# Image-patch and text-token block with convolution, attention and expert-gated attention heads

A Trainium2 kernel in raw Bass, and a series of changes to it. Each change is traced through the code, then its result is given.

The kernel handles 16 samples in four groups of four, and its sections `first`, `loop` and `last` overlap the patch stage of one group with the later stages of another. The tensor engine fills PSUM slots (`T0` and `T1` with three banks each, and the banks of `psS`), the scalar and vector engines move the results to SBUF, the pool engine builds masked keys and bias sums, and the sync queue stores the output. Each slot has a `filled` semaphore that its readers wait for, and the tensor engine waits through `reads_before` until the readers of the previous fill are done. Most other orders go through one counting semaphore per name in `PER_GROUP`, with targets computed by `upto`; the loads and the constants have semaphores of their own. In the last attention, `c_s` makes scores, `less_max`, `numerators` and `weights` turn them into gated softmax weights in `pr`, `turn_p` transposes them, `turned` copies the result to `pT`, and `c_o` multiplies them with `c_v`.

## The inputs

The reference program's inputs, by name, type and shape:

~~~text
x: float32 [16, 3, 128, 128]
txt: float32 [16, 32, 192]
L0_tok_patch_w: float32 [192, 3, 16, 16]
L0_tok_patch_b: float32 [192]
L0_tok_ln_g: float32 [192]
L0_tok_ln_b: float32 [192]
L0_tok_qkv_w: float32 [192, 576]
L0_tok_qkv_b: float32 [576]
L0_tok_proj_w: float32 [192, 192]
L0_tok_proj_b: float32 [192]
L0_tok_ff1_w: float32 [192, 768]
L0_tok_ff1_b: float32 [768]
L0_tok_ff2_w: float32 [768, 192]
L0_tok_ff2_b: float32 [192]
L0_attn_ln1_g: float32 [192]
L0_attn_ln1_b: float32 [192]
L0_attn_in_proj_w: float32 [192, 768]
L0_attn_conv_w: float32 [384, 4]
L0_attn_conv_b: float32 [384]
L0_attn_out_proj_w: float32 [384, 192]
L0_attn_ln2_g: float32 [192]
L0_attn_ln2_b: float32 [192]
L0_attn_qkv_w: float32 [192, 576]
L0_attn_qkv_b: float32 [576]
L0_attn_attn_proj_w: float32 [192, 192]
L0_attn_attn_proj_b: float32 [192]
L0_attn_ln3_g: float32 [192]
L0_attn_ln3_b: float32 [192]
L0_attn_ffn1_w: float32 [192, 768]
L0_attn_ffn1_b: float32 [768]
L0_attn_ffn2_w: float32 [768, 192]
L0_attn_ffn2_b: float32 [192]
L0_ffn_qkv_w: float32 [192, 2304]
L0_ffn_qkv_b: float32 [2304]
L0_ffn_q_norm_w: float32 [64]
L0_ffn_q_norm_b: float32 [64]
L0_ffn_k_norm_w: float32 [64]
L0_ffn_k_norm_b: float32 [64]
L0_ffn_wg_w: float32 [192, 10]
L0_ffn_wg0_w: float32 [192, 2]
L0_ffn_wg1_w: float32 [192, 2]
L0_ffn_proj_w: float32 [768, 192]
L0_ffn_proj_b: float32 [192]
~~~

## The kernel

This version passes the check below. Parts that the changes do not touch are left out, as marked.

~~~python
from contextlib import ExitStack
import numpy as np
import concourse.bass as bass
from concourse import mybir
F32 = mybir.dt.float32
ACT = mybir.ActivationFunctionType
ALU = mybir.AluOpType
AX = mybir.AxisListType
I32 = mybir.dt.int32
B, CH, IMG, P = 16, 3, 128, 16
D, F, NH = 192, 768, 12
NI, NT = (IMG // P) ** 2, 32
N = NI + NT
GS = 4
NG = B // GS
HC = 96
TA, TB = GS * NI, GS * N
HD, HD2 = D // NH, 64
DI, KC = 2 * D, 4
TILES_A, TILES_B = TA // 128, TB // 128
KP = CH * P * P // 128
EXPERTS = NH - 2
EPS = 1e-5
ROOT_SEED, ROOT_ROUNDS = 0x5F3759DF, 3
ROOT_STEPS = 3 + 3 * ROOT_ROUNDS
# ... lines 26 to 28 left out
STEPS_TEXT = {
# ... lines 30 to 61 left out
ORDER = {section: units(text)[0] for section, text in STEPS_TEXT.items()}
FIXED_SLOT = {section: units(text)[1] for section, text in STEPS_TEXT.items()}
LAST_FILL = ("c_pr", TILES_B - 1)
SLOT_OF = {"a_em": "S", "a_x0": "S", "a_f1": "T", "a_g1": "S", "a_f2": "S", "a_h2": "S", "a_qk": "D", "a_v": "S",
# ... lines 66 to 70 left out
READ_BY = {
# ... lines 72 to 86 left out
class PsumFills:
    def __init__(self):
        self.at, self.start, self.per, self.last = {}, {}, {}, {}
        total = dict.fromkeys(("T0", "T1", "S0", "S1"), 0)
        for section in ("first", "loop", "last"):
# ... lines 92 to 95 left out
            for unit in ORDER[section]:
# ... lines 97 to 106 left out
                count[slot] += 1
                self.at[section, unit] = (slot, before, count[slot])
            self.per[section] = count
            self.last[section] = sorted(set(holder.values()))
            for s in total:
                total[s] += count[s] * (NG - 1 if section == "loop" else 1)
FILLS = PsumFills()
assert FILLS.at["loop", ("b_ht", 0)][0] != FILLS.at["loop", LAST_FILL][0] != FILLS.at["last", ("b_ht", 0)][0]
PER_GROUP = {
    "x_in": 16, "txt_in": 16, "a_emb": 1, "a_stats": 2, "a_mv": 2, "a_root": ROOT_STEPS, "a_xn": 2, "x0T": 2,
    "a_h": 6, "x1T": 2, "a_qT": 1, "a_kT": 1, "a_kB": 4, "a_vB": 1, "a_max": 2, "a_sub": 2, "a_exp": 2, "a_pT": 2,
    "a_rec": 2, "a_on": 2, "a_oT": 2, "x2T": 1, "hT": 2,
    "h_tm": 1, "ln_stats": 12, "ln_mv": 12, "ln_root": 4 * ROOT_STEPS + 1, "ln_u": 12, "y_tm": 3, "lnT": 8,
    "xpad": 1, "sz": 1, "conv": 12, "conv_act": 3, "gate": 3, "x1_tm": 3, "b_qT": 1, "b_kT": 1, "b_kB": 8,
    "b_vB": 1, "b_max": 4, "b_sub": 4, "b_exp": 4, "b_pT": 4, "b_sum": 4, "b_rec": 4, "b_w": 4, "b_oT": 4, "x2_tm": 3,
    "hx": 2, "b_h": 2, "h2_tm": 3, "h2b": 1,
    "g_step": 23, "g_exp": 1, "gates": 2, "sq": 3, "qk_raw": 3, "ss": 3, "qk_root": 3 * ROOT_STEPS,
    "qkn": 3,
    "c_qkT": 3, "c_v": 4, "c_max": 4, "c_sub": 4, "c_exp": 4, "c_pT": 4, "c_sum": 4, "c_rec": 4, "c_gr": 4,
    "c_w": 4, "c_oT": 4, "out_tm": 3, "out_dma": 16, "pad": 1,
}
def program(nc, xT, txtT, patchT, ident, peT, mask, prio, vec96, vec128, patch_b, tok_ff1, tok_ff2, tok_qkv, tok_proj,
            in_proj, out_proj, qkv, attn_proj, ffn1, ffn2, ffn2_b, cqkv, cproj, cproj_b, cgate, out):
    ctx = ExitStack()
    with ctx:
        def sb(name, shape):
            return ctx.enter_context(nc.sbuf_tensor(name, shape, F32))
        def sem(name):
            return ctx.enter_context(nc.semaphore(name))
        w_patch = sb("w_patch", [128, KP, D])
        w_ident = sb("w_ident", [128, 128])
        w_pe = sb("w_pe", [HC, 2, NI])
        w_mask = sb("w_mask", [HC, 6])
        w_prio = sb("w_prio", [N, EXPERTS])
# ... lines 141 to 187 left out
        root = sb("root", [128, 3, 2 * TILES_B])
        bT = sb("bT", [HC + 1, 2, TB])
        scratch = sb("scratch", [128, DI // 128 * GS * (N + KC - 1) + 2 * DI // 128 * TB])
        n0, n1 = DI // 128 * GS * (N + KC - 1), DI // 128 * TB
        xpad = scratch[:, 0:n0].rearrange("p (c s t) -> p c s t", c=DI // 128, s=GS)
        cv = scratch[:, n0:n0 + n1].rearrange("p (c s t) -> p c s t", c=DI // 128, s=GS)
        sz = scratch[:, n0 + n1:n0 + 2 * n1].rearrange("p (c t) -> p c t", c=DI // 128)
        qkw = 2 * NH * HD2
        sq = scratch[:, 0:qkw]
        qkn = (scratch[:, qkw:2 * qkw], x_in[:, :, :].rearrange("p j t -> p (j t)"))
        heads = sb("heads", [128, 4 * TB + GS * NH * 2 * HD])
        b_qT = heads[0:HC, 0:2 * TB].rearrange("p (c t) -> p c t", c=2)
        b_kT = heads[0:HC, 2 * TB:4 * TB].rearrange("p (c t) -> p c t", c=2)
        b_vB = heads[0:N, 4 * TB:].rearrange("p (s h d) -> p s h d", s=GS, h=NH)
        c_v = heads[0:N, 0:2 * NH * HD2].rearrange("p (b h d) -> p b h d", b=2, h=NH)
        b_kB = sb("b_kB", [128, 2 * 2 * 6 * N])
        b_kBv = b_kB[0:HC, :].rearrange("p (b c h t) -> p b c h t", b=2, c=2, h=6)
        c_oT = b_kB[:, :].rearrange("p (c t) -> p c t", c=NH * HD2 // 128)
        pr = sb("pr", [N, 2, NH * N])
        pT = sb("pT", [N, NH, N])
        smax = sb("smax", [N, 2, NH])
        psum = sb("psum", [N, 2, NH])
        rec = sb("rec", [N, 2, NH])
        gr = sb("gr", [N, 2, NH])
        b_wide = sb("b_wide", [128, F // 128 * TB])
        b_h = b_wide[:, :].rearrange("p (c t) -> p c t", t=TB)
        c_qT = b_h
        c_kB = sb("c_kB", [128, NH // 2, 2, TB])
        gsm = sb("gsm", [N, 12, GS, EXPERTS + 4])
        gates = sb("gates", [N, GS, NH])
        ss = sb("ss", [128, 2 * NH])
        qk_root = sb("qk_root", [128, 3, 2 * NH])
        ps = {"T0": ctx.enter_context(nc.psum_tensor("psT0", [128, 3, 512], F32)),
              "T1": ctx.enter_context(nc.psum_tensor("psT1", [128, 3, 512], F32))}
        psS = ctx.enter_context(nc.psum_tensor("psS", [128, 2, 512], F32))
        S = {name: sem(name) for name in PER_GROUP}
        filled = {s: sem("filled_" + s) for s in ("T0", "T1", "S0", "S1")}
        loads = {n: sem("load_" + n) for n in ("patch", "vec", "tff1", "tff2", "tqkv", "tproj", "in", "out", "qkv",
                                               "proj", "ff1", "ff2", "cqkv", "cproj", "ident")}
        n_loads = {"patch": 1, "vec": 8, "tff1": 1, "tff2": 1, "tqkv": 1, "tproj": 1, "in": 1, "out": 1, "qkv": 1,
                   "proj": 1, "ff1": 1, "ff2": 1, "cqkv": 1, "cproj": 2, "ident": 1}
        s_set = sem("constants_set")
        s_mean = sem("weight_mean")
        s_centred = sem("weight_centred")
        AHEAD = ("out_tm",)
        class Where:
            def __init__(self, section, step, group_a, group_b):
                self.section, self.step, self.a, self.b = section, step, group_a, group_b
        def upto(name, group, k=None):
            return (group + (name in AHEAD)) * PER_GROUP[name] + (PER_GROUP[name] if k is None else k)
        def slot(w, unit):
            s = FILLS.at[w.section, unit][0]
            if s[0] == "T":
                return ps[s]
            return psS[:, :, :] if SLOT_OF[unit[0]] == "D" else psS[:, int(s[1]), :]
        def reads(w, units):
            most = {}
            for unit in units:
                for name, k in READ_BY[unit[0]](unit[1]):
                    most[name] = (max(k, most[name][0]) if name in most else k, w.a if unit[0][0] == "a" else w.b)
            return [(S[name], upto(name, group, k)) for name, (k, group) in most.items()]
        def reads_before(w, unit):
            return reads(w, FILLS.at[w.section, unit][1])
        def fill_count(w, unit):
            s, _, n = FILLS.at[w.section, unit]
            return w.step * FILLS.per[w.section][s] + FILLS.start[w.section][s] + n
        def fill_sem(w, unit):
            return filled[FILLS.at[w.section, unit][0]]
# ... lines 256 to 269 left out
        def col96(name, c):
            return v96[:, V96[name] + c:V96[name] + c + 1]
        def col128(name, c=0):
            return v128[:, V128[name] + c:V128[name] + c + 1]
        block = ctx.enter_context(nc.Block())
# ... lines 275 to 292 left out
            def c_pr(w, tile):
                if tile == TILES_B - 1:
                    sp.wait_ge(S["out_tm"], upto("out_tm", w.b))
                    sp.dma_start(out[w.b], hx[:, :, :]).then_inc(S["out_dma"], 16)
# ... lines 297 to 300 left out
        def _(pe):
            def chunks(out_ap, lhs, rhs, last, bias_row=True):
                k = HC + 1 if bias_row else HC
                pe.matmul(out_ap, lhs(0, k), rhs(0, k), start=True, stop=False)
                m = pe.matmul(out_ap, lhs(1, HC), rhs(1, HC), start=False, stop=True)
                if last is not None:
                    m.then_inc(last, 1)
            def all_read(w):
                for sem_read, value in reads(w, [unit for unit in FILLS.last[w.section] if unit != LAST_FILL]):
                    pe.wait_ge(sem_read, value)
# ... lines 311 to 334 left out
            def a_f1(w, j):
# ... lines 336 to 338 left out
                if w.section == "first" and j == 0:
                    pe.wait_ge(loads["tff1"], 16 * n_loads["tff1"])
                    pe.wait_ge(s_set, 1)
                src = x0T if j == 0 else x2T
                pe.wait_ge(S["x0T" if j == 0 else "x2T"], upto("x0T" if j == 0 else "x2T", w.a))
# ... lines 344 to 492 left out
            def b_out(w, tile):
                for sem_read, value in reads_before(w, ("b_out", tile)):
                    pe.wait_ge(sem_read, value)
                pe.wait_ge(loads["out"], 16 * n_loads["out"])
                pe.wait_ge(S["gate"], upto("gate", w.b))
                tm_product(w, ("b_out", tile), cv.rearrange("p c s t -> p c (s t)"), w_out, DI // 128)
# ... lines 499 to 507 left out
            def b_v(w, _):
                for sem_read, value in reads_before(w, ("b_v", 0)):
                    pe.wait_ge(sem_read, value)
                t = slot(w, ("b_v", 0))
                for s in range(GS):
                    chunks(t[0:N, s // 2, (s % 2) * D:(s % 2 + 1) * D], lambda kc, k: bT[0:k, kc, s * N:(s + 1) * N],
                           lambda kc, k: w_qkv[0:k, kc, 2 * D:3 * D], fill_sem(w, ("b_v", 0)) if s == GS - 1 else None)
# ... lines 515 to 524 left out
            def turn_p(w, unit, s):
                t = slot(w, unit)
                for h in range(NH):
                    m = pe.transpose(t[0:N, h // 4, (h % 4) * N:(h % 4 + 1) * N], pr[:, s % 2, h * N:(h + 1) * N],
                                     w_ident[0:N, 0:N])
                m.then_inc(fill_sem(w, unit), 1)
            def b_pt(w, s):
                for sem_read, value in reads_before(w, ("b_pt", s)):
                    pe.wait_ge(sem_read, value)
                pe.wait_ge(S["b_w"], upto("b_w", w.b, s + 1))
                turn_p(w, ("b_pt", s), s)
            def b_o(w, s):
# ... lines 537 to 539 left out
                pe.wait_ge(S["b_pT"], upto("b_pT", w.b, s + 1))
                pe.wait_ge(S["b_vB"], upto("b_vB", w.b))
                for h in range(NH):
                    c, row = h // 6, h % 6 // 2 * 2 * HD
# ... lines 544 to 546 left out
            def samples_of(tile):
                return -(-(tile + 1) * 128 // N)
# ... lines 549 to 566 left out
            def b_f2(w, tile):
                for sem_read, value in reads_before(w, ("b_f2", tile)):
                    pe.wait_ge(sem_read, value)
                pe.wait_ge(loads["ff2"], 16 * n_loads["ff2"])
                pe.wait_ge(S["b_h"], upto("b_h", w.b, 1))
                tm_product(w, ("b_f2", tile), b_h, w_ff2, F // 128, halves="b_h")
# ... lines 573 to 583 left out
            def c_qk(w, tile):
                for sem_read, value in reads_before(w, ("c_qk", tile)):
                    pe.wait_ge(sem_read, value)
                t = slot(w, ("c_qk", tile))
                pe.wait_ge(s_centred, 2)
                pe.wait_ge(S["lnT"], upto("lnT", w.b, 8))
                for n in range(3):
                    chunks(t[:, n, :], lambda kc, k: bT[0:k, kc, tile * 128:(tile + 1) * 128],
                           lambda kc, k: w_cqkv[0:k, kc, n * 512:(n + 1) * 512],
                           fill_sem(w, ("c_qk", tile)) if n == 2 else None)
# ... lines 594 to 602 left out
            def c_v_(w, s):
                for sem_read, value in reads_before(w, ("c_v", s)):
                    pe.wait_ge(sem_read, value)
                t = slot(w, ("c_v", s))
                half = NH * HD2 // 2
                for n in range(2):
                    f0 = 2 * NH * HD2 + n * half
                    chunks(t[0:N, n, 0:half], lambda kc, k: bT[0:k, kc, s * N:(s + 1) * N],
                           lambda kc, k: w_cqkv[0:k, kc, f0:f0 + half], fill_sem(w, ("c_v", s)) if n else None)
            def c_s(w, s):
                for sem_read, value in reads_before(w, ("c_s", s)):
                    pe.wait_ge(sem_read, value)
                t = slot(w, ("c_s", s))
                pe.wait_ge(S["c_qkT"], upto("c_qkT", w.b, ((s + 1) * N - 1) // 128 + 1))
                for n in range(NH // 2):
                    m = pe.matmul(t[0:N, n // 2, (n % 2) * 2 * N:(n % 2 + 1) * 2 * N], c_qT[:, n, s * N:(s + 1) * N],
                                  c_kB[:, n, :, s * N:(s + 1) * N], start=True, stop=True)
                m.then_inc(fill_sem(w, ("c_s", s)), 1)
            def c_pt(w, s):
                for sem_read, value in reads_before(w, ("c_pt", s)):
                    pe.wait_ge(sem_read, value)
                pe.wait_ge(S["c_w"], upto("c_w", w.b, s + 1))
                turn_p(w, ("c_pt", s), s)
            def c_o(w, s):
                for sem_read, value in reads_before(w, ("c_o", s)):
                    pe.wait_ge(sem_read, value)
                t = slot(w, ("c_o", s))
                pe.wait_ge(S["c_pT"], upto("c_pT", w.b, s + 1))
                pe.wait_ge(S["c_v"], upto("c_v", w.b, min(s + 2, GS)))
                for h in range(NH):
                    n, row = h // 2, h % 2 * HD2
                    m = pe.matmul(t[row:row + HD2, n // 3, (n % 3) * N:(n % 3 + 1) * N], c_v[:, s % 2, h, :],
                                  pT[:, h, :], start=True, stop=True)
                m.then_inc(fill_sem(w, ("c_o", s)), 1)
            def c_pr(w, tile):
                for sem_read, value in reads_before(w, ("c_pr", tile)):
                    pe.wait_ge(sem_read, value)
                pe.wait_ge(S["c_oT"], upto("c_oT", w.b, samples_of(tile)))
                tm_product(w, ("c_pr", tile), c_oT, w_cproj, NH * HD2 // 128)
            def warm(w, k):
                for sem_read, value in reads_before(w, ("warm", k)):
                    pe.wait_ge(sem_read, value)
                t = slot(w, ("warm", k))
                if w.section == "first":
                    pe.wait_ge(loads["ident"], 16 * n_loads["ident"])
                m = pe.matmul(t[:, 0:2 * D], w_ident[:, :], w_patch[:, 0:2, :], start=True, stop=True)
                m.then_inc(fill_sem(w, ("warm", k)), 1)
            sections(pe, {"warm": warm, "a_em": a_em, "a_x0": a_x0, "a_f1": a_f1, "a_g1": a_g1, "a_h2": a_h2,
# ... lines 651 to 654 left out
                          "b_pr": b_pr, "b_f1": b_f1, "b_f2": b_f2, "c_g": c_g, "c_qk": c_qk,
                          "c_qt": c_qt, "c_v": c_v_, "c_s": c_s, "c_pt": c_pt, "c_o": c_o,
                          "c_pr": c_pr}, at_end=all_read)
        @block.scalar
        def _(act):
            act.wait_ge(s_set, 1)
            act.wait_ge(loads["vec"], 16 * n_loads["vec"])
            def a_f1(w, j):
                act.wait_ge(fill_sem(w, ("a_f1", j)), fill_count(w, ("a_f1", j)))
                t = slot(w, ("a_f1", j))
                for n in range(2):
                    act.activation(a_h[:, 2 * n:2 * n + 2, :], t[:, n, :].rearrange("p (c t) -> p c t", c=2),
                                   ACT.Gelu_apprx_tanh).then_inc(S["a_h"], 1)
            def a_g1(w, j):
                act.wait_ge(fill_sem(w, ("a_g1", j)), fill_count(w, ("a_g1", j)))
                t = slot(w, ("a_g1", j))
                act.activation(a_h[:, 4:6, :], t.rearrange("p (c t) -> p c t", c=2), ACT.Gelu_apprx_tanh)\
                   .then_inc(S["a_h"], 1)
# ... lines 673 to 687 left out
            def a_e(w, t2):
                act.wait_ge(S["a_sub"], upto("a_sub", w.a, t2 + 1))
                act.activation(a_p[:, t2, :], a_p[:, t2, :], ACT.Exp, scale=HD ** -0.5).then_inc(S["a_exp"], 1)
            def a_pt(w, t2):
                act.wait_ge(fill_sem(w, ("a_pt", t2)), fill_count(w, ("a_pt", t2)))
                t = slot(w, ("a_pt", t2))
                act.activation(a_pT[:, :, :].rearrange("p (b n) t -> p b (n t)", b=2), t[:, 0:2, 0:384], ACT.Copy)\
                   .then_inc(S["a_pT"], 1)
            def a_ot(w, t2):
                act.wait_ge(fill_sem(w, ("a_ot", t2)), fill_count(w, ("a_ot", t2)))
                t = slot(w, ("a_ot", t2))
                act.activation(a_oT[0:HC, :, t2 * 128:(t2 + 1) * 128],
                               t[0:HC, 0:256].rearrange("p (c t) -> p c t", c=2), ACT.Copy)\
                   .then_inc(S["a_oT"], 1)
# ... lines 702 to 722 left out
            def b_in(w, j):
                act.wait_ge(fill_sem(w, ("b_in", j)), fill_count(w, ("b_in", j)))
                t = slot(w, ("b_in", j))
                if j == 0:
# ... lines 727 to 730 left out
                    return
                act.activation(sz, t[:, :, 0:TB], ACT.Silu).then_inc(S["sz"], 1)
                for c in range(3):
                    act.wait_ge(S["conv"], upto("conv", w.b, 10 + c))
                    act.activation(cv[:, c], cv[:, c], ACT.Silu).then_inc(S["conv_act"], 1)
            def b_q(w, _):
                act.wait_ge(fill_sem(w, ("b_q", 0)), fill_count(w, ("b_q", 0)))
                t = slot(w, ("b_q", 0))
                act.activation(b_qT, t[0:HC, 0:2, 0:TB], ACT.Copy)\
                   .then_inc(S["b_qT"], 1)
            def b_v(w, _):
                act.wait_ge(fill_sem(w, ("b_v", 0)), fill_count(w, ("b_v", 0)))
                t = slot(w, ("b_v", 0))
                for n in range(2):
                    pairs = b_vB[:, 2 * n:2 * n + 2].rearrange("p s (j two) (half d) -> p (s j) (two half) d",
                                                               two=2, half=2)
                    m = act.activation(pairs[:, :, 0:4:3, :],
                                       t[0:N, n, 0:2 * D].rearrange("p (n two d) -> p n two d", two=2, d=HD), ACT.Copy)
                m.then_inc(S["b_vB"], 1)
            def numerators(w, stage, s, head):
                act.wait_ge(S[stage + "_sub"], upto(stage + "_sub", w.b, s + 1))
                act.activation(pr[:, s % 2, :], pr[:, s % 2, :], ACT.Exp, scale=head ** -0.5)\
                   .then_inc(S[stage + "_exp"], 1)
            def turned(w, stage, s):
                act.wait_ge(fill_sem(w, (stage + "_pt", s)), fill_count(w, (stage + "_pt", s)))
                t = slot(w, (stage + "_pt", s))
                act.activation(pT[:, :, :].rearrange("p (b h) t -> p b (h t)", b=3), t[0:N, :, 0:4 * N], ACT.Copy)\
                   .then_inc(S[stage + "_pT"], 1)
            def b_o(w, s):
                act.wait_ge(fill_sem(w, ("b_o", s)), fill_count(w, ("b_o", s)))
                t = slot(w, ("b_o", s))
                act.activation(bT[0:HC, :, s * N:(s + 1) * N], t[0:HC, 0:2 * N].rearrange("p (c t) -> p c t", c=2),
                               ACT.Copy).then_inc(S["b_oT"], 1)
            def b_f1(w, j):
                act.wait_ge(fill_sem(w, ("b_f1", j)), fill_count(w, ("b_f1", j)))
                t = slot(w, ("b_f1", j))
                act.activation(b_h[:, 3 * j:3 * j + 3, :], t[:, :, 0:TB], ACT.Gelu)\
                   .then_inc(S["b_h"], 1)
            def c_g(w, _):
                act.wait_ge(S["g_step"], upto("g_step", w.b, 4))
                act.activation(gsm[:, 1], gsm[:, 1], ACT.Exp).then_inc(S["g_exp"], 1)
            def c_qk(w, tile):
                act.wait_ge(fill_sem(w, ("c_qk", tile)), fill_count(w, ("c_qk", tile)))
                t = slot(w, ("c_qk", tile))
                if tile > 0:
                    act.wait_ge(S["ss"], upto("ss", w.b, tile))
                act.activation(sq.rearrange("p (b n) -> p b n", b=3), t[:, :, :], ACT.Square).then_inc(S["sq"], 1)
                if tile == 2:
                    act.wait_ge(fill_sem(w, ("c_qt", 0)), fill_count(w, ("c_qt", 0)))
                act.activation(qkn[tile % 2].rearrange("p (b n) -> p b n", b=3), t[:, :, :], ACT.Copy)\
                   .then_inc(S["qk_raw"], 1)
            def c_qt(w, tile):
                act.wait_ge(fill_sem(w, ("c_qt", tile)), fill_count(w, ("c_qt", tile)))
                t = slot(w, ("c_qt", tile))
                tv = t[:, :, :].rearrange("p b (n t) -> p (b n) t", t=128)
                cols = slice(tile * 128, (tile + 1) * 128)
                act.activation(c_qT[:, :, cols], tv[:, 0:6, :], ACT.Identity, scale=col128("q_w"), bias=col128("q_b"))
                for par in range(2):
                    r = slice(64 * par, 64 * par + 64)
                    m = act.activation(c_kB[r, :, par, cols], tv[r, 6:12, :], ACT.Identity, scale=col128("k_w")[r, :],
                                       bias=col128("k_b")[r, :])
                m.then_inc(S["c_qkT"], 1)
            def c_v_(w, s):
                act.wait_ge(fill_sem(w, ("c_v", s)), fill_count(w, ("c_v", s)))
                t = slot(w, ("c_v", s))
                if s >= 2:
                    act.wait_ge(S["c_oT"], upto("c_oT", w.b, s - 1))
                half = NH * HD2 // 2
                act.activation(c_v[:, s % 2, :, :].rearrange("p (b h) d -> p b h d", b=2),
                               t[0:N, :, 0:half].rearrange("p b (h d) -> p b h d", d=HD2), ACT.Copy)\
                   .then_inc(S["c_v"], 1)
            def c_o(w, s):
                act.wait_ge(fill_sem(w, ("c_o", s)), fill_count(w, ("c_o", s)))
                t = slot(w, ("c_o", s))
                act.activation(c_oT[:, :, s * N:(s + 1) * N].rearrange("p (b n) t -> p b n t", b=2),
                               t[:, :, 0:3 * N].rearrange("p b (n t) -> p b n t", t=N), ACT.Copy)\
                   .then_inc(S["c_oT"], 1)
            sections(act, {"a_f1": a_f1, "a_g1": a_g1, "a_qk": a_qk, "a_v": a_v, "a_e": a_e, "a_pt": a_pt,
                           "a_ot": a_ot, "b_ht": b_ht, "b_u": b_u, "b_in": b_in, "b_q": b_q,
                           "b_v": b_v, "b_e": lambda w, s: numerators(w, "b", s, HD),
                           "b_pt": lambda w, s: turned(w, "b", s), "b_o": b_o, "b_f1": b_f1,
                           "c_qk": c_qk, "c_qt": c_qt, "c_v": c_v_, "c_g": c_g,
                           "c_e": lambda w, s: numerators(w, "c", s, HD2), "c_pt": lambda w, s: turned(w, "c", s),
                           "c_o": c_o})
        @block.vector
        def _(dve):
            for t in (x0T, x1T, x2T, a_oT, bT):
                dve.memset(t[HC:HC + 1, 0, :], 1.0)
            dve.memset(a_vB[:, :, :, :], 0.0)
            dve.memset(b_vB[:, :, :, :], 0.0)
            dve.memset(c_kB[:, :, :, :], 0.0).then_inc(s_set, 1)
            dve.wait_ge(s_set, 1)
            for odd in range(2):
                c = odd * (HD + 1) + HD
                m = dve.memset(a_vB[64 * odd:64 * odd + 64, :, :, c:c + 1], 1.0)
            m.then_inc(s_set, 1)
            dve.wait_ge(loads["vec"], 16 * n_loads["vec"])
            for c in range(2):
                dve.tensor_scalar(w_pe[:, c, :], w_pe[:, c, :], col96("tok_b", c), None, ALU.add).then_inc(s_set, 1)
            dve.wait_ge(s_set, 4)
            def inverse_root(tile, n, name, group, done, starts):
                x, y, t = (tile[:, r, 0:n] for r in range(3))
                count = [done]
                def ordered(ins):
                    ins.then_inc(S[name], 1)
                    count[0] += 1
                    dve.wait_ge(S[name], upto(name, group, count[0]))
                for start in starts:
                    ordered(start())
                ordered(dve.tensor_scalar(y.bitcast(I32), x.bitcast(I32), 1, None, ALU.logical_shift_right))
                ordered(dve.tensor_scalar(y.bitcast(I32), y.bitcast(I32), -1.0, float(ROOT_SEED), ALU.mult, ALU.add))
                for _ in range(ROOT_ROUNDS):
                    ordered(dve.tensor_tensor(t, y, y, ALU.mult))
                    ordered(dve.scalar_tensor_tensor(out=t, in0=t, scalar=-0.5, in1=x, op0=ALU.mult, op1=ALU.mult))
                    ordered(dve.scalar_tensor_tensor(out=y, in0=t, scalar=1.5, in1=y, op0=ALU.add, op1=ALU.mult))
            def a_en(w, _):
                dve.wait_ge(fill_sem(w, ("a_em", 0)), fill_count(w, ("a_em", 0)))
                t = slot(w, ("a_em", 0))
                pb = w_patch_b[:, :].unsqueeze(1).to_broadcast([128, TILES_A, D])
                dve.tensor_tensor(a_emb[:, :, :], t[:, 0:TILES_A * D].rearrange("p (n d) -> p n d", n=TILES_A), pb,
                                  ALU.add)\
# ... lines 852 to 862 left out
                for n in range(TILES_A):
                    dve.tensor_scalar(a_emb[:, n, :], a_emb[:, n, :], a_mv[:, n, 0:1], a_root[:, 1, n:n + 1],
                                      ALU.subtract, ALU.mult).then_inc(S["a_xn"], 1)
            def a_x0(w, _):
                dve.wait_ge(fill_sem(w, ("a_x0", 0)), fill_count(w, ("a_x0", 0)))
# ... lines 868 to 900 left out
            def a_pr(w, _):
                dve.wait_ge(fill_sem(w, ("a_pr", 0)), fill_count(w, ("a_pr", 0)))
                t = slot(w, ("a_pr", 0)).rearrange("p (c t) -> p c t", c=2)
                dve.tensor_tensor(x2T[0:HC, :, :], t[0:HC, :, :], x0T[0:HC, :, :], ALU.add)\
                   .then_inc(S["x2T"], 1)
            def statistics(w, n, src, tile):
                dve.bn_stats(bn[:, tile, :], src[:, tile, :]).then_inc(S["ln_stats"], 1)
            def moments(w, n):
                dve.wait_ge(S["ln_stats"], upto("ln_stats", w.b, 3 * n + TILES_B))
                dve.tensor_copy(seen[:, TILES_A:TILES_A + TILES_B], bn[:, :, 0])
                for tile in range(TILES_B):
                    dve.bn_aggr(mv[:, tile, :], bn[:, tile, :]).then_inc(S["ln_mv"], 1)
                dve.wait_ge(S["ln_mv"], upto("ln_mv", w.b, 3 * n + 3))
            def deviations(w, n):
                one = lambda: dve.tensor_scalar(root[:, 0, 0:TILES_B], mv[:, :, 1], EPS, None, ALU.add)
                both = lambda: dve.tensor_scalar(root[:, 0, TILES_B:2 * TILES_B], mv[:, :, 1], 1.0 + EPS, EPS * EPS,
                                                 ALU.mult, ALU.add)
                inverse_root(root, TILES_B * (1 if n else 2), "ln_root", w.b, n * ROOT_STEPS + (1 if n else 0),
                             [one] if n else [one, both])
            def normalise(w, n, src, scale):
                for tile in range(TILES_B):
                    dve.tensor_scalar(u[:, tile, :], src[:, tile, :], mv[:, tile, 0:1], scale[:, tile:tile + 1],
                                      ALU.subtract, ALU.mult).then_inc(S["ln_u"], 1)
            def b_ht(w, _):
                dve.wait_ge(fill_sem(w, ("b_ht", 0)), fill_count(w, ("b_ht", 0)))
# ... lines 926 to 932 left out
                for tile in range(TILES_B):
                    dve.tensor_scalar(xr[:, tile, :], h_tm[:, tile, :], mv[:, tile, 0:1], root[:, 1, tile:tile + 1],
                                      ALU.subtract, ALU.mult).then_inc(S["y_tm"], 1)
            def b_u(w, n):
                dve.wait_ge(fill_sem(w, ("b_u", n)), fill_count(w, ("b_u", n)))
# ... lines 938 to 969 left out
            def residual(w, unit, name, out_t, in_t):
                dve.wait_ge(fill_sem(w, unit), fill_count(w, unit))
                t = slot(w, unit)
                tile = unit[1]
                dve.tensor_tensor(out_t[:, tile, :], t[:, 0, 0:D], in_t[:, tile, :], ALU.add).then_inc(S[name], 1)
                dve.wait_ge(S[name], upto(name, w.b, tile + 1))
# ... lines 976 to 982 left out
            def b_out(w, tile):
                dve.wait_ge(S["y_tm"], upto("y_tm", w.b, tile + 1))
                sum_and_norm(w, ("b_out", tile), "x1_tm", xr, 1)
            def b_k(w, _):
                dve.wait_ge(fill_sem(w, ("b_k", 0)), fill_count(w, ("b_k", 0)))
                t = slot(w, ("b_k", 0))
                dve.tensor_copy(b_kT, t[0:HC, 0:2, 0:TB])\
                   .then_inc(S["b_kT"], 1)
            def less_max(w, stage, s):
# ... lines 992 to 994 left out
                dve.tensor_reduce(mx, t, AX.X, ALU.max).then_inc(S[stage + "_max"], 1)
                dve.wait_ge(S[stage + "_max"], upto(stage + "_max", w.b, s + 1))
                dve.tensor_tensor(pr[:, s % 2, :].rearrange("p (b h k) -> p b h k", b=3, k=N), t,
                                  mx.unsqueeze(3).to_broadcast([N, 3, 4, N]), ALU.subtract)\
                   .then_inc(S[stage + "_sub"], 1)
            def weights(w, stage, s):
                e = pr[:, s % 2, :].rearrange("p (h k) -> p h k", k=N)
                dve.wait_ge(S[stage + "_exp"], upto(stage + "_exp", w.b, s + 1))
                dve.tensor_reduce(psum[:, s % 2, :], e, AX.X, ALU.add).then_inc(S[stage + "_sum"], 1)
                dve.wait_ge(S[stage + "_sum"], upto(stage + "_sum", w.b, s + 1))
                dve.reciprocal(rec[:, s % 2, :], psum[:, s % 2, :]).then_inc(S[stage + "_rec"], 1)
                dve.wait_ge(S[stage + "_rec"], upto(stage + "_rec", w.b, s + 1))
                factor = rec
                if stage == "c":
                    dve.wait_ge(S["gates"], upto("gates", w.b))
                    dve.tensor_tensor(gr[:, s % 2, :], rec[:, s % 2, :], gates[:, s, :], ALU.mult)\
                       .then_inc(S["c_gr"], 1)
                    dve.wait_ge(S["c_gr"], upto("c_gr", w.b, s + 1))
                    factor = gr
                dve.tensor_tensor(e, e, factor[:, s % 2, :].unsqueeze(2).to_broadcast([N, NH, N]), ALU.mult)\
                   .then_inc(S[stage + "_w"], 1)
            def b_pr(w, tile):
                sum_and_norm(w, ("b_pr", tile), "x2_tm", xr, 2)
            def b_f2(w, tile):
                dve.wait_ge(S["hx"], upto("hx", w.b))
                sum_and_norm(w, ("b_f2", tile), "h2_tm", hx, 3)
            def c_g(w, _):
                dve.wait_ge(fill_sem(w, ("c_g", 0)), fill_count(w, ("c_g", 0)))
                t = slot(w, ("c_g", 0))[0:N, 0:GS * (EXPERTS + 4)].rearrange("p (s k) -> p s k", s=GS)
                step = [0]
                def ordered(ins):
                    ins.then_inc(S["g_step"], 1)
                    step[0] += 1
                    dve.wait_ge(S["g_step"], upto("g_step", w.b, step[0]))
                def rows(n, lo, hi):
                    return gsm[:, n, :, lo:hi]
                def spread(ap, k):
                    return ap.to_broadcast([N, GS, k])
                pairs = lambda n, at: gsm[:, n, :, at:at + 4].rearrange("p s (a b) -> p s a b", b=2)
                E_ = EXPERTS
                mx = rows(0, 0, 1)
                mx2 = gsm[:, 0, :, 1:3]
                ordered(dve.tensor_reduce(gsm[:, 0, :, 0], t[:, :, 0:E_], AX.X, ALU.max))
                ordered(dve.tensor_reduce(mx2, t[:, :, E_:E_ + 4].rearrange("p s (a b) -> p s a b", b=2), AX.X, ALU.max))
                ordered(dve.tensor_tensor(rows(1, 0, E_), t[:, :, 0:E_], spread(mx, E_), ALU.subtract))
                m = dve.tensor_tensor(pairs(1, E_), t[:, :, E_:E_ + 4].rearrange("p s (a b) -> p s a b", b=2),
                                      mx2.unsqueeze(3).to_broadcast([N, GS, 2, 2]), ALU.subtract)
                ordered(m)
                dve.wait_ge(S["g_exp"], upto("g_exp", w.b))
                e = rows(1, 0, E_)
                prio_b = w_prio[:, :].unsqueeze(1).to_broadcast([N, GS, E_])
                def first_of_largest(values, n):
                    top = gsm[:, n, :, 0:1]
                    ordered(dve.tensor_reduce(gsm[:, n, :, 0], values, AX.X, ALU.max))
                    ordered(dve.tensor_tensor(rows(n + 1, 0, E_), values, spread(top, E_), ALU.is_equal))
                    ordered(dve.tensor_tensor(rows(n + 1, 0, E_), rows(n + 1, 0, E_), prio_b, ALU.mult))
                    ordered(dve.tensor_reduce(gsm[:, n, :, 1], rows(n + 1, 0, E_), AX.X, ALU.max))
                    ordered(dve.tensor_tensor(rows(n + 2, 0, E_), rows(n + 1, 0, E_), spread(gsm[:, n, :, 1:2], E_),
                                              ALU.is_equal))
                first_of_largest(e, 2)
                ordered(dve.scalar_tensor_tensor(out=rows(5, 0, E_), in0=rows(4, 0, E_), scalar=-2.0, in1=e,
                                                 op0=ALU.mult, op1=ALU.add))
                first_of_largest(rows(5, 0, E_), 6)
                ordered(dve.tensor_tensor(rows(9, 0, E_), rows(4, 0, E_), rows(8, 0, E_), ALU.add))
                ordered(dve.tensor_tensor(rows(9, 0, E_), rows(9, 0, E_), e, ALU.mult))
                ordered(dve.tensor_reduce(gsm[:, 10, :, 0], rows(9, 0, E_), AX.X, ALU.add))
                ordered(dve.tensor_reduce(gsm[:, 10, :, 1:3], pairs(1, E_), AX.X, ALU.add))
                ordered(dve.reciprocal(gsm[:, 11, :, 0:3], gsm[:, 10, :, 0:3]))
                ordered(dve.tensor_tensor(gsm[:, 10, :, 4:6], rows(1, E_, E_ + 2), spread(gsm[:, 11, :, 1:2], 2),
                                          ALU.mult))
                ordered(dve.scalar_tensor_tensor(out=gsm[:, 10, :, 6], in0=gsm[:, 10, :, 4], scalar=4.0,
                                                 in1=gsm[:, 11, :, 2], op0=ALU.mult, op1=ALU.mult))
                ordered(dve.scalar_tensor_tensor(out=gsm[:, 10, :, 7], in0=gsm[:, 10, :, 5], scalar=4.0,
                                                 in1=gsm[:, 11, :, 0], op0=ALU.mult, op1=ALU.mult))
                dve.tensor_tensor(gates[:, :, 0:2], rows(1, E_ + 2, E_ + 4), spread(gsm[:, 10, :, 6:7], 2), ALU.mult)\
                   .then_inc(S["gates"], 1)
                dve.tensor_tensor(gates[:, :, 2:NH], rows(9, 0, E_), spread(gsm[:, 10, :, 7:8], E_), ALU.mult)\
                   .then_inc(S["gates"], 1)
                assert step[0] == PER_GROUP["g_step"], step[0]
            def c_qk(w, tile):
                dve.wait_ge(S["sq"], upto("sq", w.b, tile + 1))
                dve.tensor_reduce(ss[:, :], sq.rearrange("p (h d) -> p h d", d=HD2), AX.X, ALU.add)\
                   .then_inc(S["ss"], 1)
                dve.wait_ge(S["ss"], upto("ss", w.b, tile + 1))
                inverse_root(qk_root, 2 * NH, "qk_root", w.b, tile * ROOT_STEPS, [
                    lambda: dve.tensor_scalar(qk_root[:, 0, :], ss[:, :], 1.0 / HD2, EPS, ALU.mult, ALU.add)])
                dve.wait_ge(S["qk_raw"], upto("qk_raw", w.b, tile + 1))
                qk = qkn[tile % 2].rearrange("p (h d) -> p h d", d=HD2)
                dve.tensor_tensor(qk, qk, qk_root[:, 1, :].unsqueeze(2).to_broadcast([128, 2 * NH, HD2]), ALU.mult)\
                   .then_inc(S["qkn"], 1)
            def c_pr(w, tile):
                dve.wait_ge(S["h2b"], upto("h2b", w.b))
                residual(w, ("c_pr", tile), "out_tm", hx, h_tm)
            def centre_weights():
                dve.wait_ge(loads["cqkv"], 16 * n_loads["cqkv"])
                for kc, k in ((0, HC + 1), (1, HC)):
                    wv = w_cqkv[0:k, kc, 0:qkw].rearrange("p (h d) -> p h d", d=HD2)
                    dve.tensor_reduce(w_mean[0:k, kc, :], wv, AX.X, ALU.add).then_inc(s_mean, 1)
                    dve.wait_ge(s_mean, kc + 1)
                    dve.scalar_tensor_tensor(out=wv, in0=w_mean[0:k, kc, :].unsqueeze(2).to_broadcast([k, 2 * NH, HD2]),
                                             scalar=-1.0 / HD2, in1=wv, op0=ALU.mult, op1=ALU.add)\
                       .then_inc(s_centred, 1)
            sections(dve, {"a_en": a_en, "a_x0": a_x0, "a_f2": lambda w, j: a_f2_chunk(w, "a_f2", j, 0),
# ... lines 1098 to 1106 left out
        def _(pool):
            pool.wait_ge(loads["vec"], 16 * n_loads["vec"])
            def spread(out_ap, in_ap, k):
                return pool.tensor_tensor(out_ap, in_ap.unsqueeze(1).to_broadcast([HC, 6, k]),
                                          w_mask[:, :].unsqueeze(2).to_broadcast([HC, 6, k]), ALU.mult)
            def a_s(w, t2):
                if t2 == 1:
                    pool.wait_ge(fill_sem(w, ("a_s", 0)), fill_count(w, ("a_s", 0)))
                else:
                    pool.wait_ge(S["a_kT"], upto("a_kT", w.a))
                for c in range(2):
                    spread(a_kB[:, c], a_kT[:, c, t2 * 128:(t2 + 1) * 128], 128).then_inc(S["a_kB"], 1)
            def b_s(w, s):
                if s >= 2:
# ... lines 1121 to 1123 left out
                for c in range(2):
                    spread(b_kBv[:, s % 2, c], b_kT[:, c, s * N:(s + 1) * N], N).then_inc(S["b_kB"], 1)
            def b_pr(w, tile):
                if tile < TILES_B - 1:
# ... lines 1128 to 1132 left out
                pool.wait_ge(S["hx"], upto("hx", w.b, 1))
                pool.tensor_tensor(hx[:, :, :], hx[:, :, :], bias, ALU.add).then_inc(S["hx"], 1)
            def b_f2(w, tile):
                if tile < TILES_B - 1:
                    return
                pool.wait_ge(S["h2_tm"], upto("h2_tm", w.b))
                bias = w_cproj_b[:, :].unsqueeze(1).to_broadcast([128, TILES_B, D])
                pool.tensor_tensor(h_tm[:, :, :], hx[:, :, :], bias, ALU.add).then_inc(S["h2b"], 1)
            sections(pool, {"a_s": a_s, "b_s": b_s, "b_pr": b_pr, "b_f2": b_f2})
def positions():
# ... lines 1143 to 1148 left out
    return pe
def chunked(a, rows):
    return np.ascontiguousarray(a.reshape(-1, rows, a.shape[-1]).transpose(1, 0, 2))
def with_bias(a, b):
    row = np.stack([b, np.zeros_like(b)])[None]
    return np.ascontiguousarray(np.concatenate([chunked(a, HC), row], axis=0))
def kernel(**inputs):
# ... lines 1156 to 1196 left out
    args = {k: nc.dram_tensor(f"in_{k}", a.shape, mybir.dt.from_np(a.dtype), kind="ExternalInput").ap()
            for k, a in arrays.items()}
    res = nc.dram_tensor("out", (B * N, D), F32, kind="ExternalOutput").ap()
# ... lines 1200 to 1203 left out
~~~

## The check

Each version is built for the chip and then run in the instruction-level simulator with its race detector on. The run must end, and the outputs must be finite and agree with the reference within bounds. A version can fail by a data race (a PSUM bank conflict among them), a semaphore race, a deadlock, NaN or inf, wrong values, a read of memory that it has not written, or a refusal by the build. The simulator fills memory that was never written with NaN and refuses most reads of bytes that still belong to an earlier tile.

## Change 1, to the kernel above

~~~diff
--- before.py
+++ after.py
@@ -632,7 +632,7 @@
                 for h in range(NH):
                     n, row = h // 2, h % 2 * HD2
                     m = pe.matmul(t[row:row + HD2, n // 3, (n % 3) * N:(n % 3 + 1) * N], c_v[:, s % 2, h, :],
-                                  pT[:, h, :], start=True, stop=True)
+                                  pT[:, h % 2 * (NH // 2) + n, :], start=True, stop=True)
                 m.then_inc(fill_sem(w, ("c_o", s)), 1)
             def c_pr(w, tile):
                 for sem_read, value in reads_before(w, ("c_pr", tile)):
~~~

In `c_o`, the `pT` plane that the matmul for head `h` reads becomes `h % 2 * (NH // 2) + n` instead of `h`. Two things are to be checked: whether the plane read for head `h` holds that head's weights in the order in which `c_s` and `turn_p` place them, and whether that plane pairs with the `c_v` head and the output rows of the same matmul.

`c_s` multiplies pair `n` of `c_qT` by `c_kB[:, n, :, ...]`. Its two 96-column blocks are heads `2n` and `2n + 1`: the scalar engine writes parity `par` on rows `64 * par` onward, and the other rows keep the zero of the memset. The pair lands in bank `n // 2` at `(n % 2) * 2 * N`, so block `h` of the twelve is head `h`. `turn_p` puts block `h` of `pr` in bank `h // 4`, place `h % 4`, and `turned` copies the banks into planes `(b h)`. Plane `h` therefore holds head `h`. The new index reads plane 6 for `h = 1`, plane 1 for `h = 2` and plane 7 for `h = 3`; only heads 0 and 11 keep their own.

The same matmul takes `c_v[:, s % 2, h, :]`, the values of head `h`, and writes rows from `h % 2 * HD2` of chunk `n`, the place of head `h`. Ten of twelve heads thus apply another head's weights, with that head's gate, to their values. Every number is finite, but `c_oT` is wrong, `c_pr` sums over all of it, and `out` receives wrong values.

Verdict: it gives wrong values.

Result: the version gave wrong values.

~~~text
output 0 (16, 96, 192): relative error 2.004e-01 (under 2e-2 is asked for); farthest at (6, 69, 131): -4.655374526977539 for 5.027702331542969
~~~

## Change 2, to the kernel above

~~~diff
--- before.py
+++ after.py
@@ -122,7 +122,7 @@
     "hx": 2, "b_h": 2, "h2_tm": 3, "h2b": 1,
     "g_step": 23, "g_exp": 1, "gates": 2, "sq": 3, "qk_raw": 3, "ss": 3, "qk_root": 3 * ROOT_STEPS,
     "qkn": 3,
-    "c_qkT": 3, "c_v": 4, "c_max": 4, "c_sub": 4, "c_exp": 4, "c_pT": 4, "c_sum": 4, "c_rec": 4, "c_gr": 4,
+    "c_qkT": 3, "c_v": 4, "c_mid": 4, "c_max": 4, "c_sub": 4, "c_exp": 4, "c_pT": 4, "c_sum": 4, "c_rec": 4, "c_gr": 4,
     "c_w": 4, "c_oT": 4, "out_tm": 3, "out_dma": 16, "pad": 1,
 }
 def program(nc, xT, txtT, patchT, ident, peT, mask, prio, vec96, vec128, patch_b, tok_ff1, tok_ff2, tok_qkv, tok_proj,
@@ -212,9 +212,9 @@
         b_wide = sb("b_wide", [128, F // 128 * TB])
         b_h = b_wide[:, :].rearrange("p (c t) -> p c t", t=TB)
         c_qT = b_h
-        c_kB = sb("c_kB", [128, NH // 2, 2, TB])
+        c_kT = sb("c_kT", [128, NH // 2, TB])
         gsm = sb("gsm", [N, 12, GS, EXPERTS + 4])
-        gates = sb("gates", [N, GS, NH])
+        gates = sb("gates", [N, GS, 2, NH // 2])
         ss = sb("ss", [128, 2 * NH])
         qk_root = sb("qk_root", [128, 3, 2 * NH])
         ps = {"T0": ctx.enter_context(nc.psum_tensor("psT0", [128, 3, 512], F32)),
@@ -615,8 +615,14 @@
                 t = slot(w, ("c_s", s))
                 pe.wait_ge(S["c_qkT"], upto("c_qkT", w.b, ((s + 1) * N - 1) // 128 + 1))
                 for n in range(NH // 2):
-                    m = pe.matmul(t[0:N, n // 2, (n % 2) * 2 * N:(n % 2 + 1) * 2 * N], c_qT[:, n, s * N:(s + 1) * N],
-                                  c_kB[:, n, :, s * N:(s + 1) * N], start=True, stop=True)
+                    for odd in (1, 0):
+                        r, at = slice(HD2 * odd, HD2 * odd + HD2), odd * (NH // 2) + n
+                        if at == 4:
+                            pe.wait_ge(S["c_mid"], upto("c_mid", w.b, s + 1))
+                        m = pe.matmul(t[0:N, at // 4, (at % 4) * N:(at % 4 + 1) * N], c_qT[r, n, s * N:(s + 1) * N],
+                                      c_kT[r, n, s * N:(s + 1) * N], start=True, stop=True)
+                        if at == 7:
+                            m.then_inc(S["c_mid"], 1)
                 m.then_inc(fill_sem(w, ("c_s", s)), 1)
             def c_pt(w, s):
                 for sem_read, value in reads_before(w, ("c_pt", s)):
@@ -632,7 +638,7 @@
                 for h in range(NH):
                     n, row = h // 2, h % 2 * HD2
                     m = pe.matmul(t[row:row + HD2, n // 3, (n % 3) * N:(n % 3 + 1) * N], c_v[:, s % 2, h, :],
-                                  pT[:, h, :], start=True, stop=True)
+                                  pT[:, h % 2 * (NH // 2) + n, :], start=True, stop=True)
                 m.then_inc(fill_sem(w, ("c_o", s)), 1)
             def c_pr(w, tile):
                 for sem_read, value in reads_before(w, ("c_pr", tile)):
@@ -785,11 +791,8 @@
                 tv = t[:, :, :].rearrange("p b (n t) -> p (b n) t", t=128)
                 cols = slice(tile * 128, (tile + 1) * 128)
                 act.activation(c_qT[:, :, cols], tv[:, 0:6, :], ACT.Identity, scale=col128("q_w"), bias=col128("q_b"))
-                for par in range(2):
-                    r = slice(64 * par, 64 * par + 64)
-                    m = act.activation(c_kB[r, :, par, cols], tv[r, 6:12, :], ACT.Identity, scale=col128("k_w")[r, :],
-                                       bias=col128("k_b")[r, :])
-                m.then_inc(S["c_qkT"], 1)
+                act.activation(c_kT[:, :, cols], tv[:, 6:12, :], ACT.Identity, scale=col128("k_w"),
+                               bias=col128("k_b")).then_inc(S["c_qkT"], 1)
             def c_v_(w, s):
                 act.wait_ge(fill_sem(w, ("c_v", s)), fill_count(w, ("c_v", s)))
                 t = slot(w, ("c_v", s))
@@ -817,8 +820,7 @@
             for t in (x0T, x1T, x2T, a_oT, bT):
                 dve.memset(t[HC:HC + 1, 0, :], 1.0)
             dve.memset(a_vB[:, :, :, :], 0.0)
-            dve.memset(b_vB[:, :, :, :], 0.0)
-            dve.memset(c_kB[:, :, :, :], 0.0).then_inc(s_set, 1)
+            dve.memset(b_vB[:, :, :, :], 0.0).then_inc(s_set, 1)
             dve.wait_ge(s_set, 1)
             for odd in range(2):
                 c = odd * (HD + 1) + HD
@@ -1066,9 +1068,10 @@
                                                  in1=gsm[:, 11, :, 2], op0=ALU.mult, op1=ALU.mult))
                 ordered(dve.scalar_tensor_tensor(out=gsm[:, 10, :, 7], in0=gsm[:, 10, :, 5], scalar=4.0,
                                                  in1=gsm[:, 11, :, 0], op0=ALU.mult, op1=ALU.mult))
-                dve.tensor_tensor(gates[:, :, 0:2], rows(1, E_ + 2, E_ + 4), spread(gsm[:, 10, :, 6:7], 2), ALU.mult)\
+                dve.tensor_tensor(gates[:, :, :, 0], rows(1, E_ + 2, E_ + 4), spread(gsm[:, 10, :, 6:7], 2), ALU.mult)\
                    .then_inc(S["gates"], 1)
-                dve.tensor_tensor(gates[:, :, 2:NH], rows(9, 0, E_), spread(gsm[:, 10, :, 7:8], E_), ALU.mult)\
+                dve.tensor_tensor(gates[:, :, :, 1:], rows(9, 0, E_).rearrange("p s (n two) -> p s two n", two=2),
+                                  gsm[:, 10, :, 7:8].unsqueeze(3).to_broadcast([N, GS, 2, E_ // 2]), ALU.mult)\
                    .then_inc(S["gates"], 1)
                 assert step[0] == PER_GROUP["g_step"], step[0]
             def c_qk(w, tile):
~~~

`c_s` multiplies each head's 64 rows of `c_qT` and a dense `c_kT` separately, parity-major with a `c_mid` wait, and `gates` and `c_o` take that head order. Two things are to be checked: whether every operand in `weights` matches in shape with `gates` now four-dimensional, and whether matmuls from different row halves never write one PSUM bank at the same time.

Slices of `rec`, `psum` and `gr` at `s % 2` are 96 × 12, while `gates[:, s, :]` is now 96 × 2 × 6. Its steps are 6 and 1, so it walks twelve consecutive words. The Trainium skill ("SBUF — State Buffer") describes an operand as a start address with its own step and count pairs, so twelve elements meet twelve and twelve are written; `warm` likewise feeds `w_patch[:, 0:2, :]` into a flat `t[:, 0:2 * D]`. Word `odd * 6 + n` meets the block that `c_s` places at `at`. `c_g` stores heads 0 and 1 at `n = 0` and expert `2j + two` at `[two, j + 1]`, and `c_o` reads plane `h % 2 * 6 + n`, so all three agree.

Rows 0 to 63 write `at` 0 to 5, and rows 64 to 127 write 6 to 11. With bank `at // 4`, only bank 1 is shared, by 4 and 5 with 6 and 7. Block 7, issued at `n = 1`, raises `c_mid` to `4 * w.b + s + 1`; matmuls complete in order, so block 6 is done too. Block 4 waits for that count at `n = 4`, and block 5 follows it.

Verdict: it passes the check.

Result: the version passed the check.

## Change 3, on top of change 2

This one passes the check and is taken as given; later changes start from it.

~~~diff
--- before.py
+++ after.py
@@ -1009,7 +1009,8 @@
                 factor = rec
                 if stage == "c":
                     dve.wait_ge(S["gates"], upto("gates", w.b))
-                    dve.tensor_tensor(gr[:, s % 2, :], rec[:, s % 2, :], gates[:, s, :], ALU.mult)\
+                    dve.tensor_tensor(gr[:, s % 2, :], rec[:, s % 2, :],
+                                      gates[:, s].rearrange("p o n -> p (o n)"), ALU.mult)\
                        .then_inc(S["c_gr"], 1)
                     dve.wait_ge(S["c_gr"], upto("c_gr", w.b, s + 1))
                     factor = gr
~~~

## Change 4, on top of change 3

~~~diff
--- before.py
+++ after.py
@@ -638,7 +638,7 @@
                 for h in range(NH):
                     n, row = h // 2, h % 2 * HD2
                     m = pe.matmul(t[row:row + HD2, n // 3, (n % 3) * N:(n % 3 + 1) * N], c_v[:, s % 2, h, :],
-                                  pT[:, h % 2 * (NH // 2) + n, :], start=True, stop=True)
+                                  pT[:, h, :], start=True, stop=True)
                 m.then_inc(fill_sem(w, ("c_o", s)), 1)
             def c_pr(w, tile):
                 for sem_read, value in reads_before(w, ("c_pr", tile)):
~~~

In `c_o`, the matmul for head `h` reads `pT[:, h, :]` instead of the plane at `h % 2 * (NH // 2) + n`. Two things are to be checked: whether plane `h` of `pT` holds head `h` given the column order `at` in `c_s`, and whether the gates applied through `gr` belong to the head whose `c_v` each plane multiplies.

In `c_s` the column block is `at = odd * (NH // 2) + n` for head `2n + odd`. Blocks 0 to 5 are heads 0, 2, 4, 6, 8, 10, and blocks 6 to 11 are heads 1, 3, 5, 7, 9, 11. `turn_p` transposes block by block and `turned` copies the three banks into planes in the same order, so plane `p` of `pT` holds head `2 * (p % 6) + p // 6`. For `h = 1`, `pT[:, h, :]` is head 2; for `h = 5` it is head 10; for `h = 6` it is head 1. Only planes 0 and 11 hold the head of their own number.

`weights` multiplies in block order: `rec` and `gates[:, s]` flattened as `(o n)` put the gate of head 2 on block 1. Each plane is thus one head's softmax with that head's gate. `c_o` multiplies plane 1 with `c_v[:, s % 2, 1, :]` and writes rows 64 to 127 of chunk 0, the place of head 1. Weights and gate of head 2 act on the values of head 1, and ten heads are mixed this way. The waits are unaffected and the sums are finite, but `c_pr` projects a wrong `c_oT` into `out`.

Verdict: it gives wrong values.

Result: the version gave wrong values.

~~~text
output 0 (16, 96, 192): relative error 2.008e-01 (under 2e-2 is asked for); farthest at (2, 79, 92): -5.432168006896973 for 3.945631265640259
~~~
